# A change to a kernel

A Trainium2 kernel in raw Bass. Each change is traced through the code before it is run; then its result is given, and at the end why.

## The inputs

From the reference program:

~~~python
kernel_name = 'mk_gps_d2_gnn_r8_18c931'
~~~

The reference program's inputs, by name, type and shape:

~~~text
x: float32 [6250, 256]
src: int32 [100000]
dst: int32 [100000]
edge_weight: float32 [100000]
L0_gnn_W_l: float32 [256, 256]
L0_gnn_b_l: float32 [256]
L0_gnn_W_r: float32 [256, 256]
L0_gnn_b_r: float32 [256]
L0_gnn_att: float32 [8, 32]
L0_gnn_bias: float32 [256]
L0_mix_Wq: float32 [256, 256]
L0_mix_bq: float32 [256]
L0_mix_Wk: float32 [256, 256]
L0_mix_bk: float32 [256]
L0_mix_Wv: float32 [256, 256]
L0_mix_bv: float32 [256]
L0_mix_Wfc: float32 [256, 256]
L0_mix_bfc: float32 [256]
L0_ffn_Wg: float32 [256, 8]
L0_ffn_bg: float32 [8]
L0_ffn_W1: float32 [8, 256, 512]
L0_ffn_b1: float32 [8, 512]
L0_ffn_W2: float32 [8, 512, 256]
L0_ffn_b2: float32 [8, 256]
L1_gnn_W1: float32 [256, 64]
L1_gnn_b1: float32 [64]
L1_gnn_W2: float32 [64, 256]
L1_gnn_b2: float32 [256]
L1_mix_w_qkv: float32 [256, 768]
L1_mix_b_qkv: float32 [768]
L1_mix_kln_g: float32 [32]
L1_mix_kln_b: float32 [32]
L1_mix_vln_g: float32 [32]
L1_mix_vln_b: float32 [32]
L1_mix_w1: float32 [256, 256]
L1_mix_b1: float32 [256]
L1_mix_w2: float32 [256, 256]
L1_mix_b2: float32 [256]
L1_ffn_gate_w: float32 [256, 8]
L1_ffn_gate_b: float32 [8]
L1_ffn_w1: float32 [8, 256, 1024]
L1_ffn_b1: float32 [8, 1024]
L1_ffn_w2: float32 [8, 1024, 256]
L1_ffn_b2: float32 [8, 256]
~~~

## The kernel

This version passes the check below. Parts that the changes do not touch are left out, as marked.

~~~python
from contextlib import ExitStack
import numpy as np
import concourse.bass as bass
from concourse import mybir
ALU = mybir.AluOpType
ACT = mybir.ActivationFunctionType
AX = mybir.AxisListType
F32 = mybir.dt.float32
BF16 = mybir.dt.bfloat16
I32 = mybir.dt.int32
U32 = mybir.dt.uint32
P = 128
N = 6250
D = 256
E = 100000
# ... lines 16 to 18 left out
NB = (N + P - 1) // P
LAST = N - (NB - 1) * P
NP = NB * P
NT = (E + P - 1) // P
EP = NT * P
GS = 8
NG = (NT + NB - 1 + GS - 1) // GS
# ... lines 26 to 31 stand in the diff
CH = P // H
CS = NS // CH
CL = CS * P
# ... lines 35 to 37 left out
MH = 64
NE = 8
F0 = 512
T0 = (2 * N) // P + 1 + NE - 1
T0 += T0 % 2
F1 = 1024
CAP = -(-5 * N // (4 * NE))
# ... lines 45 to 50 stand in the diff
    def did(self, ins):
        ins.then_inc(self.sem, 1)
        self.n += 1
    def sync(self):
        self.eng.wait_ge(self.sem, self.base + self.n)
    def begin(self, per):
        self.first, self.per, self.n = self.base + self.n, per, 0
    def at(self, k):
        self.base, self.n = self.first + k * self.per, 0
    def end(self, steps):
        assert self.n == self.per, (self.n, self.per)
        self.base, self.n = self.first + steps * self.per, 0
def pipeline(eng, count, unroll, *stages):
    stages = [(stage + (count,))[0:3] for stage in stages]
    most = max(lag for lag, _, _ in stages)
    def emit(k):
        for lag, work, n in stages:
            if 0 <= k - lag < n:
                work(k - lag, (k - lag) % unroll, (k - lag) // unroll)
    first = -(-most // unroll) + 1
    last = min(n for _, _, n in stages) // unroll
    if last - first < 2:
        first = last = 0
    for k in range(first * unroll):
        emit(k)
    if last > first:
        with eng.Fori(first, last) as i:
            for j in range(unroll):
                for lag, work, _ in stages:
                    work(i * unroll + (j - lag), (j - lag) % unroll, i + (j - lag) // unroll)
    for k in range(last * unroll, count + most):
        emit(k)
def at_least(k, n):
    return not isinstance(k, int) or k >= n
# ... lines 85 to 90 left out
def edge_steps(nc, m, a):
    with ExitStack() as ctx:
        def sb(name, shape, dt=F32):
            return ctx.enter_context(nc.sbuf_tensor("es_" + name, shape, dt))
        def ps(name):
            return ctx.enter_context(nc.psum_tensor("es_" + name, [P, 512], F32))
        pads = sb("pads", [1, 2, EP - E], I32)
        padw = sb("padw", [1, EP - E])
        ends = sb("ends", [1, 2, NT], I32)
        endb = sb("endb", [1, 2, NT], I32)
        endf = sb("endf", [1, 2, NT])
        zero = sb("zero", [1, NT])
# ... lines 103 to 109 stand in the diff
        cnt = sb("cnt", [P, SJ])
        tsel = sb("tsel", [P, SJ])
        qsel = sb("qsel", [P, SJ])
        breal = sb("breal", [P, SJ])
        boff = sb("boff", [P, SJ])
# ... lines 115 to 120 stand in the diff
        fs = m.big0[:, SPAD:2 * SPAD].rearrange("p (j e) -> p j e", e=P)
        fd = m.big0[:, 2 * SPAD:3 * SPAD].rearrange("p (j e) -> p j e", e=P)
        fl = m.big0[:, 3 * SPAD:4 * SPAD].rearrange("p (j e) -> p j e", e=P)
        bank = [ps(f"bank{i}") for i in range(4)]
        copied, padset = m.sem("es_copied"), m.sem("es_padset")
        padded, endsin, planned = m.sem("es_padded"), m.sem("es_endsin"), m.sem("es_planned")
        spread, spreadback, ioted = m.sem("es_spread"), m.sem("es_spreadback"), m.sem("es_ioted")
        rowsin, stored, floats = m.sem("es_rowsin"), m.sem("es_stored"), m.sem("es_floats")
# ... lines 129 to 134 stand in the diff
        xpad, xin = m.sem("es_xpad"), m.sem("es_xin")
        with nc.Block() as block:
            @block.sync
            def _(sp):
                tiles = a["dst"][0:(NT - 1) * P].rearrange("(t e) -> e t", e=P)
                sp.dma_start(ends[:, 0, 0:NT - 1], tiles[0:1, :], allow_slow_non_contiguous=True).then_inc(endsin, 16)
                sp.dma_start(ends[:, 1, 0:NT - 1], tiles[P - 1:P, :], allow_slow_non_contiguous=True).then_inc(endsin, 16)
                sp.dma_start(ends[:, 0, NT - 1:NT], a["dst"][(NT - 1) * P:(NT - 1) * P + 1].rearrange("(a n) -> a n", a=1)).then_inc(endsin, 16)
                sp.dma_start(m.src_p[0:E].rearrange("(a n) -> a n", a=16), a["src"].rearrange("(a n) -> a n", a=16)).then_inc(copied, 16)
                sp.dma_start(m.dst_p[0:E].rearrange("(a n) -> a n", a=16), a["dst"].rearrange("(a n) -> a n", a=16)).then_inc(copied, 16)
                sp.dma_start(m.w_p[0:E].rearrange("(a n) -> a n", a=16), a["edge_weight"].rearrange("(a n) -> a n", a=16)).then_inc(copied, 16)
                sp.wait_ge(padset, 3)
# ... lines 147 to 159 stand in the diff
                for q in range(4):
                    lo, hi = q * (NB - 1) // 4, (q + 1) * (NB - 1) // 4
                    act.dma_start(x[:, lo:hi, :], a["x"][lo * P:hi * P, :].rearrange("(b p) d -> p b d", p=P)).then_inc(xin, 16)
# ... lines 163 to 165 left out
                for buf in (m.buf0_d, m.buf1_d):
                    rows = buf.shape[0] // P
                    for lo in range(0, rows, ZT):
                        hi = min(rows, lo + ZT)
                        act.dma_start(buf[lo * P:hi * P, :].rearrange("(p b) d -> p (b d)", p=P), zeros[:, 0:(hi - lo) * D]).then_inc(zeroed, 16)
                        n += 16
                act.wait_ge(zeroed, n)
            @block.gpsimd
            def _(pool):
# ... lines 175 to 180 left out
                nc.gpsimd.iota(tio[:, :], [[1, NT]], base=0, channel_multiplier=0,
                               allow_small_or_imprecise_dtypes=True).then_inc(ioted, 1)
                nc.gpsimd.iota(sval[:, :], [[P, SJ]], base=0, channel_multiplier=1,
                               allow_small_or_imprecise_dtypes=True).then_inc(ioted, 1)
                pool.wait_ge(planned, 1)
                pool.wait_ge(copied, 48)
                pool.wait_ge(padded, 48)
                for j in range(SJ):
                    at = bass.IndirectOffsetOnAxis(ap=tidx[:, j:j + 1], axis=0)
                    for rows, table in ((rs, m.src_p), (rd, m.dst_p), (rw, m.w_p)):
                        nc.gpsimd.indirect_dma_start(rows[:, j, :], None, table.rearrange("(t e) -> t e", e=P), at)\
                            .then_inc(rowsin, 16)
            @block.vector
# ... lines 194 to 199 stand in the diff
                nc.vector.memset(pads[:, 1, :], N).then_inc(padset, 1)
                nc.vector.memset(padw[:, :], 1.0).then_inc(padset, 1)
                c.did(nc.vector.memset(zero[:, :], 0.0))
# ... lines 203 to 223 left out
                for j in range(SJ):
                    c.did(nc.vector.tensor_scalar(junk[:, :], bc[:, 0, :], sval[:, j:j + 1], None, ALU.is_le, ALU.add,
                                                  accum_out=cnt[:, j:j + 1]))
                    c.sync()
                c.did(nc.vector.tensor_scalar(tsel[:, :], cnt[:, :], -1.0, None, ALU.add))
                c.sync()
                nc.vector.tensor_copy(tidx[:, :], tsel[:, :]).then_inc(planned, 1)
                for j in range(SJ):
                    c.did(nc.vector.scalar_tensor_tensor(junk[:, :], tio[:, :], tsel[:, j:j + 1], bc[:, 1, :],
                                                         ALU.is_equal, ALU.mult, accum_out=qsel[:, j:j + 1]))
                    c.sync()
                c.did(nc.vector.tensor_tensor(breal[:, :], qsel[:, :], sval[:, :], ALU.add))
                c.sync()
                c.did(nc.vector.tensor_scalar(boff[:, :], breal[:, :], float(P), None, ALU.mult))
# ... lines 238 to 243 stand in the diff
                dve.wait_ge(rowsin, 16 * 3 * SJ)
                nc.vector.tensor_copy(fd[:, :, :], rd[:, :, :]).then_inc(floats, 1)
                nc.vector.tensor_copy(fs[:, :, :], rs[:, :, :]).then_inc(floats, 1)
                dve.wait_ge(floats, 1)
# ... lines 248 to 257 stand in the diff
                for i in range(4):
                    last = nc.tensor.matmul(bank[i][:, 0:ndst], ones[:, :], row[:, i // 2, (i % 2) * ndst:(i % 2 + 1) * ndst],
# ... lines 260 to 268 stand in the diff
                        last = nc.tensor.transpose(bank[q % 4][:, i * P:(i + 1) * P], rows[:, 4 * (q % 2) + i, :], m.ident[:, :])
# ... lines 270 to 275 stand in the diff
    if which == 1:
        act.wait_ge(s_var, 1)
        nc.scalar.activation(m.tmp1[:, :], m.tmp0[:, :], ACT.Sqrt).then_inc(s_std, 1)
# ... lines 279 to 292 left out
def project_nodes(nc, m, a):
    with ExitStack() as ctx:
        def sb(name, shape, dt=F32):
            return ctx.enter_context(nc.sbuf_tensor("pn_" + name, shape, dt))
# ... lines 297 to 311 left out
        bank = [ctx.enter_context(nc.psum_tensor(f"pn_bank{i}", [P, 512], F32)) for i in range(8)]
# ... lines 313 to 316 left out
        s = {n: m.sem("pn_" + n) for n in names}
        xt_stored, xl_stored = [s["xtst0"], s["xtst1"]], [s["xlst0"], s["xlst1"]]
        with nc.Block() as block:
            @block.sync
            def _(sp):
# ... lines 322 to 326 left out
                for out, w in ((bcol[:, 0, :], "L0_gnn_b_l"), (bcol[:, 1, :], "L0_gnn_b_r")):
                    sp.dma_start(out, a[w].rearrange("(c p) -> p c", p=P), allow_slow_non_contiguous=True).then_inc(s["weights"], 16)
                sp.dma_start(attc[:, :], a["L0_gnn_att"].rearrange("h c -> (h c)").rearrange("(c p) -> p c", p=P), allow_slow_non_contiguous=True).then_inc(s["weights"], 16)
# ... lines 330 to 405 left out
            def _(pe):
# ... lines 407 to 424 left out
                def project(k, u, r):
# ... lines 426 to 433 left out
                def gram(k, u, r):
                    rows = LAST if isinstance(k, int) and k == NB - 1 else P
# ... lines 436 to 442 left out
def score_edges(nc, m, a):
    with ExitStack() as ctx:
        def sb(name, shape, dt=F32):
            return ctx.enter_context(nc.sbuf_tensor("se_" + name, shape, dt))
# ... lines 447 to 449 left out
        HS = GS // 2
        idx = sb("idx", [P, 4, HS], U32)
        xj = sb("xj", [P, 2, GS, LW])
        half_of = lambda u: xj[:, u // 2, (u % 2) * HS:(u % 2 + 1) * HS, :]
        oh, identb = sb("oh", [P, 2, GS, P], BF16), sb("identb", [P, P], BF16)
# ... lines 455 to 463 left out
        landed, stored = [s[f"xj{u}"] for u in range(4)], [s[f"st{u}"] for u in range(4)]
        key = m.big1[:, 0:CL]
        table = m.xl_d.rearrange("b p d -> (b p) d")
        with nc.Block() as block:
            @block.gpsimd
            def _(pool):
                def gather(h, u, r):
                    if at_least(h, 4):
                        pool.wait_ge(landed[u], 16 * HS * r)
                        pool.wait_ge(s["z_ready"], 2 * h - 6)
                        pool.wait_ge(stored[u], 16 * r)
                    nc.gpsimd.tensor_copy(idx[:, u, :], m.src[:, bass.ds(h * HS, HS)]).then_inc(s["indexed"], 1)
                    pool.wait_ge(s["indexed"], h + 1)
                    pool.sem_inc(s["issued"], 1)
                    for k in range(HS):
                        nc.gpsimd.indirect_dma_start(half_of(u)[:, k, :], None, table,
                                                     bass.IndirectOffsetOnAxis(ap=idx[:, u, k:k + 1], axis=0)).then_inc(landed[u], 16)
# ... lines 481 to 589 left out
def normalise_edges(nc, m, a):
    with ExitStack() as ctx:
        def sb(name, shape, dt=F32):
            return ctx.enter_context(nc.sbuf_tensor("ne_" + name, shape, dt))
# ... lines 594 to 596 left out
        rows = sb("rows", [1, 6, P])
        bank = [ctx.enter_context(nc.psum_tensor(f"ne_bank{i}", [P, 512], F32)) for i in range(4)]
# ... lines 599 to 672 left out
                    V.tensor_copy(v if forward else v[:, :, ::-1], hc(rows[:, 1, :])).then_inc(s["rows"], 1)
# ... lines 674 to 716 left out
def aggregate_edges(nc, m, a):
    with ExitStack() as ctx:
        def sb(name, shape, dt=F32):
            return ctx.enter_context(nc.sbuf_tensor("ae_" + name, shape, dt))
        v = sb("v", [P, 3, GS, AW])
        oh = sb("oh", [P, 2, GS, P])
        bank = [ctx.enter_context(nc.psum_tensor(f"ae_bank{i}", [P, 512], F32)) for i in range(8)]
# ... lines 724 to 727 left out
        landed = [s["in0"], s["in1"], s["in2"]]
# ... lines 729 to 735 left out
        with nc.Block() as block:
# ... lines 737 to 783 left out
                        V.tensor_tensor(to, to, bank[k][:, 0:AW], ALU.add).then_inc(s["added"], 1)
# ... lines 785 to 788 left out
            def _(pe):
                def total(g, w, r):
                    pe.wait_ge(s["oh_ready"], g + 1)
                    pe.wait_ge(s["ex_ready"], g + 1)
                    pe.wait_ge(s["low_ready"], g + 1)
                    for k in range(GS):
                        if k == LOW:
                            pe.wait_ge(s["high_ready"], g + 1)
                        if at_least(g, 1):
                            pe.wait_ge(s["added"], GS * (g - 1) + k + 1)
                        nc.tensor.matmul(bank[k][:, 0:AW], oh[:, w % 2, k, :], v[:, w % 3, k, :], start=True, stop=True)\
                            .then_inc(s["summed"], 1)
# ... lines 801 to 803 left out
def of_block(t, k):
    return t[:, bass.ds(k, 1), :].rearrange("p a d -> p (a d)")
# ... lines 806 to 824 left out
def finish_attention(nc, m, a):
    with ExitStack() as ctx:
        def sb(name, shape, dt=F32):
            return ctx.enter_context(nc.sbuf_tensor("fa_" + name, shape, dt))
# ... lines 829 to 839 left out
        bank = [ctx.enter_context(nc.psum_tensor(f"fa_bank{i}", [P, 512], F32)) for i in range(6)]
        s = {n: m.sem("fa_" + n) for n in ("weights masked sums_made sums_back a_made a_back kv_made t1_made t1_back m0_made m0_back x0 x1 x2 x3 xt0 xt1 xt2 xt3 xb_ready mixed "
                                           "ga_ready gb_ready res_ready sqrt_in sqrt chain stat").split()}
        x_in, xt_in = [s[f"x{u}"] for u in range(4)], [s[f"xt{u}"] for u in range(4)]
        with nc.Block() as block:
            @block.sync
            def _(sp):
# ... lines 847 to 850 left out
                sp.dma_start(bq[:, :], a["L0_mix_bq"].rearrange("(c p) -> p c", p=P), allow_slow_non_contiguous=True).then_inc(s["weights"], 16)
                sp.dma_start(bias[:, :], a["L0_gnn_bias"].partition_broadcast(P)).then_inc(s["weights"], 16)
                sp.dma_start(bfc[:, :], a["L0_mix_bfc"].partition_broadcast(P)).then_inc(s["weights"], 16)
                def load(k, u, r):
# ... lines 855 to 861 left out
                    sp.dma_start(xt[:, u, :], block_rows(m.xnt_d, k)).then_inc(xt_in[u], 16)
# ... lines 863 to 882 left out
            def _(dve):
# ... lines 884 to 934 left out
                def stats(k, u, r):
                    dve.wait_ge(s["res_ready"], k + 1)
                    V.bn_stats(of_block(m.st, k), m.acc[:, bass.ds(k, 1), 0:D].rearrange("p a d -> p (a d)")).then_inc(s["stat"], 1)
# ... lines 938 to 943 left out
            def _(pe):
# ... lines 945 to 976 left out
                def mix(k, u, r):
                    pe.wait_ge(xt_in[u], 16 * (r + 1))
# ... lines 979 to 985 left out
def top_one(V, c, m, score, mask, best, cand):
# ... lines 987 to 989 left out
    c.did(V.tensor_tensor(cand, score, best[:, :].unsqueeze(2).to_broadcast([P, NB, NE]), ALU.is_equal))
    c.sync()
    c.did(V.tensor_tensor(cand, cand, e8, ALU.mult))
    c.sync()
    c.did(V.tensor_reduce(m.tmp1[:, :], cand, AX.X, ALU.min))
# ... lines 995 to 997 left out
def route(nc, m, a, layer):
    with ExitStack() as ctx:
        def sb(name, shape, dt=F32):
            return ctx.enter_context(nc.sbuf_tensor(f"r{layer}_" + name, shape, dt))
        wg, bg = sb("wg", [P, KC, NE]), sb("bg", [P, NE])
# ... lines 1003 to 1010 stand in the diff
        sf = sb("sf", [P, 2, NB])
        disp = sb("disp", [P, 2, 7, D])
        didx = sb("didx", [P, 2, 2, 7], U32)
        bank = [ctx.enter_context(nc.psum_tensor(f"r{layer}_bank{i}", [P, 512], F32)) for i in range(8)]
        s = {n: m.sem(f"r{layer}_" + n) for n in ("weights masks var std xn_ready xt_made xt_ready g_made g_back counted "
                                                  "totals chain l_in exped slots d_ready indexed issued sent0 sent1 experts").split()}
# ... lines 1017 to 1022 left out
        with nc.Block() as block:
# ... lines 1024 to 1029 left out
            def _(pool):
                nc.gpsimd.memset(tri[:, :], 1.0).then_inc(s["masks"], 1)
                nc.gpsimd.memset(valid[:, :], 1.0).then_inc(s["masks"], 1)
                nc.gpsimd.memset(notfirst[:, :, :], 1.0).then_inc(s["masks"], 1)
# ... lines 1034 to 1043 left out
                def dispatch(g, u, r):
                    if at_least(g, 2):
                        pool.wait_ge(sent[u], 16 * 7 * pairs * r)
                    for e in range(pairs):
                        nc.gpsimd.tensor_copy(didx[:, u, e, :], m.slots[:, e, bass.ds(g * 7, 7)]).then_inc(s["indexed"], 1)
                    pool.wait_ge(s["d_ready"], 7 * g + 7)
                    pool.sem_inc(s["issued"], 1)
                    pool.wait_ge(s["indexed"], pairs * (g + 1))
                    pool.sem_inc(s["issued"], 1)
# ... lines 1053 to 1061 left out
            def _(dve):
# ... lines 1063 to 1071 left out
                def gate(k, u, r):
                    dve.wait_ge(s["g_made"], k + 1)
                    V.tensor_tensor(of_block(score, k), bank[4 + u % 2][:, 0:NE], bg[:, :], ALU.add).then_inc(s["g_back"], 1)
# ... lines 1075 to 1214 left out
def experts0(nc, m, a):
    with ExitStack() as ctx:
        def sb(name, shape, dt=F32):
            return ctx.enter_context(nc.sbuf_tensor("e0_" + name, shape, dt))
# ... lines 1219 to 1223 left out
        bank = [ctx.enter_context(nc.psum_tensor(f"e0_bank{i}", [P, 512], F32)) for i in range(8)]
# ... lines 1225 to 1228 left out
        with nc.Block() as block:
# ... lines 1230 to 1282 left out
            def _(pe):
# ... lines 1284 to 1291 left out
                def up(j, u, r):
# ... lines 1293 to 1310 left out
                def down(j, u, r):
# ... lines 1312 to 1322 left out
def combine_and_project(nc, m, a):
    with ExitStack() as ctx:
        def sb(name, shape, dt=F32):
            return ctx.enter_context(nc.sbuf_tensor("cp_" + name, shape, dt))
        G = 7
        NGR = NB // G
        idx = sb("idx", [P, 2, 2, G], U32)
# ... lines 1330 to 1332 left out
        bank = [ctx.enter_context(nc.psum_tensor(f"cp_bank{i}", [P, 512], F32)) for i in range(6)]
        s = {n: m.sem("cp_" + n) for n in ("indexed issued y0 y1 used stat chain weights var std xn_ready xt_made xt_ready "
# ... lines 1335 to 1338 left out
        with nc.Block() as block:
            @block.gpsimd
            def _(pool):
                def gather(g, u, r):
                    if at_least(g, 2):
                        pool.wait_ge(y_in[u], 16 * G * 2 * r)
                        pool.wait_ge(s["used"], g - 1)
                    for e in range(2):
                        nc.gpsimd.tensor_copy(idx[:, u, e, :], m.back[:, e, bass.ds(g * G, G)]).then_inc(s["indexed"], 1)
                    pool.wait_ge(s["indexed"], 2 * (g + 1))
                    pool.sem_inc(s["issued"], 1)
                    for i in range(G):
                        for e in range(2):
                            nc.gpsimd.indirect_dma_start(y[:, u, e, i, :], None, m.y0_d,
                                                         bass.IndirectOffsetOnAxis(ap=idx[:, u, e, i:i + 1], axis=0))\
                                .then_inc(y_in[u], 16)
                pipeline(pool, NGR, 2, (0, gather))
            @block.sync
            def _(sp):
                sp.dma_start(w1[:, :, :], a["L1_gnn_W1"].rearrange("(c p) n -> p c n", p=P)).then_inc(s["weights"], 16)
                def store(g, u, r):
# ... lines 1360 to 1362 left out
                    sp.dma_start(m.t_d[bass.ds(g * G, G)].rearrange("b p n -> p b n"), m.table[:, bass.ds(g * G, G), :])\
                        .then_inc(s["stored"], 16)
                pipeline(sp, NGR, 2, (0, store))
                sp.wait_ge(s["xt_stored"], 16 * NGR)
                sp.wait_ge(s["stored"], 16 * NGR)
# ... lines 1368 to 1427 left out
            def _(pe):
# ... lines 1429 to 1436 left out
                def project(g, i):
# ... lines 1438 to 1443 left out
                    for q in range(KC):
                        last = nc.tensor.matmul(bank[4 + i % 2][:, 0:MH], xt[:, i, q * P:(q + 1) * P], w1[:, q, :],
                                                start=(q == 0), stop=(q == KC - 1))
                    last.then_inc(s["h_made"], 1)
                def work(g, u, r):
                    for i in range(G + 2):
                        if i < G:
                            turn(g, i)
                        if i >= 2:
                            project(g, i - 2)
                pe.wait_ge(s["weights"], 16)
                pipeline(pe, NGR, 2, (0, work))
def convolve(nc, m, a, which):
    with ExitStack() as ctx:
# ... lines 1458 to 1468 stand in the diff
            wkv, bkv = sb("wkv", [P, KC, 2, H, HC]), sb("bkv", [P, 2, H, HC])
            wmean, bmean = sb("wmean", [P, KC, 2, H]), sb("bmean", [P, 2, H])
            kvb, sq = sb("kvb", [P, 2, H, HC]), sb("sq", [P, 2, H, HC])
            var, std, rstd = sb("var", [P, 2, H]), sb("std", [P, 2, H]), sb("rstd", [P, 2, H])
            kn, vn = sb("kn", [P, KC, P + 1]), sb("vn", [P, D])
            s.update({n: m.sem("v0_" + n) for n in ("chain centred kv_made kvb_ready squared summed16 var_ready std_ready rstd_ready "
                                                    "kn_ready kv_used").split()})
            mixed = s["kv_made"]
        else:
            w2, b2 = sb("w2", [P, KC, D]), sb("b2", [P, D])
            ht, xb = sb("ht", [P, KC, P]), sb("xb", [P, D])
            s.update({n: m.sem("v1_" + n) for n in "ht_made ht_ready out_made xn_ready xb_ready mixed res_ready".split()})
            mixed = s["ht_made"]
# ... lines 1482 to 1501 stand in the diff
                    w = a["L1_mix_w_qkv"].rearrange("(c p) (h t d) -> c t p h d", p=P, h=H, t=3)
                    b = a["L1_mix_b_qkv"].rearrange("(h t d) -> t h d", h=H, t=3)
                    for t in range(2):
# ... lines 1505 to 1510 left out
                def load(k, u, r):
                    if at_least(k, 1):
                        sp.wait_ge(mixed, k)
                    sp.dma_start(xt[:, :], block_rows(m.xnt_d, k)).then_inc(s["xt_in"], 16)
                pipeline(sp, NB, 1, (0, load))
            @block.vector
            def _(dve):
                V = nc.vector
                V.memset(m.agg[:, :, :], 0.0).then_inc(s["zeroed"], 1)
                dve.wait_ge(s["zeroed"], 1)
# ... lines 1521 to 1531 left out
                def one_hot(g, u):
                    if at_least(g, 2):
                        dve.wait_ge(s["summed"], g - 1)
                    V.tensor_tensor(oh[:, u, :, :], m.iota[:, :].unsqueeze(1).to_broadcast([P, GS, P]),
                                    m.dl[:, bass.ds(g * GS, GS)].unsqueeze(2).to_broadcast([P, GS, P]),
                                    ALU.is_equal).then_inc(s["oh_ready"], 1)
                def add(g, u):
                    dve.wait_ge(s["summed"], g + 1)
                    blocks = blocks_of(nc, m, mybir.EngineType.DVE, g * GS, GS)
                    for k in range(GS):
                        t = g * GS + k
                        if at_least(t, 1):
                            dve.wait_ge(s["added"], t)
                        V.tensor_tensor(of_block(m.agg, blocks[k]), of_block(m.agg, blocks[k]), bank[u][:, k * MH:(k + 1) * MH],
                                        ALU.add).then_inc(s["added"], 1)
# ... lines 1547 to 1595 left out
            def _(act):
# ... lines 1597 to 1613 left out
                if which == 0:
                    pipeline(act, NB, 1, (1, root), (0, square))
                else:
# ... lines 1617 to 1629 stand in the diff
                    pe.wait_ge(s["xt_in"], 16 * (k + 1))
                    if at_least(k, 1):
                        pe.wait_ge(s["kvb_ready"], k)
# ... lines 1633 to 1636 left out
                def sum_kv(k, u, r):
                    rows_ = LAST if isinstance(k, int) and k == NB - 1 else P
                    first, final = isinstance(k, int) and k == 0, isinstance(k, int) and k == NB - 1
# ... lines 1640 to 1646 left out
                def up(k, u, r):
                    pe.wait_ge(s["xt_in"], 16 * (k + 1))
# ... lines 1649 to 1655 left out
                def down(k, u, r):
                    pe.wait_ge(s["ht_ready"], k + 1)
                    if at_least(k, 1):
                        pe.wait_ge(s["mixed"], k)
# ... lines 1660 to 1672 stand in the diff
    with ExitStack() as ctx:
        def sb(name, shape, dt=F32):
            return ctx.enter_context(nc.sbuf_tensor("fm_" + name, shape, dt))
        b1row = sb("b1row", [P, MH])
# ... lines 1677 to 1681 left out
        s = {n: m.sem("fm_" + n) for n in "weights chain table stored kvt t_made t_back m_made".split()}
# ... lines 1683 to 1685 left out
        with nc.Block() as block:
            @block.sync
            def _(sp):
# ... lines 1689 to 1694 left out
                for h in range(P // HC):
                    o = slice(h * HC, (h + 1) * HC)
                    for out, v in ((vg, "L1_mix_vln_g"), (vb, "L1_mix_vln_b")):
                        sp.dma_start(out[o, :], a[v].rearrange("(p c) -> p c", c=1), allow_slow_non_contiguous=True).then_inc(s["weights"], 16)
                sp.dma_start(b1[:, :], a["L1_mix_b1"].rearrange("(c p) -> p c", p=P), allow_slow_non_contiguous=True).then_inc(s["weights"], 16)
                for h in range(H):
                    p0 = h * HC % P
                    sp.dma_start(bq[p0:p0 + HC, h * HC // P:h * HC // P + 1],
                                 a["L1_mix_b_qkv"][3 * h * HC:(3 * h + 1) * HC].rearrange("(p c) -> p c", c=1),
                                 allow_slow_non_contiguous=True).then_inc(s["weights"], 16)
                sp.wait_ge(s["table"], 1)
                sp.dma_start(m.t_d.rearrange("b p n -> p b n"), m.table[:, :, :]).then_inc(s["stored"], 16)
                sp.wait_ge(s["stored"], 16)
            @block.vector
            def _(dve):
# ... lines 1710 to 1733 left out
                V.scalar_tensor_tensor(m.table[:, :, :], m.agg[:, :, :], 0.0, dinv, ALU.max, ALU.mult).then_inc(s["table"], 1)
# ... lines 1735 to 1758 left out
def finish_convolution(nc, m, a):
    with ExitStack() as ctx:
        def sb(name, shape, dt=F32):
            return ctx.enter_context(nc.sbuf_tensor("fc_" + name, shape, dt))
        w2, ut, us = sb("w2", [MH + 1, D]), sb("ut", [MH + 1, 4, P]), sb("us", [P, 4, MH])
        bank = [ctx.enter_context(nc.psum_tensor(f"fc_bank{i}", [P, 512], F32)) for i in range(6)]
        s = {n: m.sem("fc_" + n) for n in "weights chain ones u_ready ut_made ut_ready made res_ready stat".split()}
        with nc.Block() as block:
            @block.sync
            def _(sp):
                sp.dma_start(w2[0:MH, :], a["L1_gnn_W2"]).then_inc(s["weights"], 16)
                sp.dma_start(w2[MH:MH + 1, :], a["L1_gnn_b2"].rearrange("(a n) -> a n", a=1)).then_inc(s["weights"], 16)
            @block.vector
            def _(dve):
                V, c = nc.vector, Chain(dve, s["chain"])
                V.memset(ut[MH:MH + 1, :, :], 1.0).then_inc(s["ones"], 1)
                c.did(V.tensor_tensor(m.agg[:, :, :], m.agg[:, :, :], m.table[:, :, :], ALU.add))
                c.sync()
                def scale(k, u, r):
                    if at_least(k, 4):
                        dve.wait_ge(s["ut_made"], k - 3)
                    V.tensor_scalar(us[:, u, :], of_block(m.agg, k), m.dinv[:, bass.ds(k, 1)], None, ALU.mult).then_inc(s["u_ready"], 1)
# ... lines 1781 to 1784 left out
                def stats(k, u, r):
                    dve.wait_ge(s["res_ready"], k + 1)
                    V.bn_stats(of_block(m.st, k), of_block(m.acc, k)[:, 0:D]).then_inc(s["stat"], 1)
                pipeline(dve, NB, 4, (0, scale), (5, finish), (6, stats))
            @block.scalar
            def _(act):
                def evacuate(k, u, r):
# ... lines 1792 to 1794 left out
                    nc.scalar.copy(ut[0:MH, u, :], bank[u][0:MH, 0:P]).then_inc(s["ut_ready"], 1)
                pipeline(act, NB, 4, (0, evacuate))
            @block.tensor
            def _(pe):
                def turn(k, u, r):
# ... lines 1800 to 1802 left out
                    nc.tensor.matmul(bank[u][0:MH, 0:P], us[:, u, :], m.ident[:, :], start=True, stop=True).then_inc(s["ut_made"], 1)
                def project(k, u, r):
# ... lines 1805 to 1819 left out
def experts1(nc, m, a):
    with ExitStack() as ctx:
        def sb(name, shape, dt=F32):
            return ctx.enter_context(nc.sbuf_tensor("e1_" + name, shape, dt))
# ... lines 1824 to 1832 left out
        bank = [ctx.enter_context(nc.psum_tensor(f"e1_bank{i}", [P, 512], F32)) for i in range(8)]
# ... lines 1834 to 1836 left out
        with nc.Block() as block:
            @block.sync
            def _(sp):
# ... lines 1840 to 1843 left out
                def load(j, v, r):
# ... lines 1845 to 1847 left out
                    if v % 2 == 0 and at_least(j, 4):
                        u, e = v // 2, 2 * r + v // 2
                        sp.wait_ge(s["down"], j - 2)
# ... lines 1851 to 1857 left out
            def _(dve):
# ... lines 1859 to 1869 left out
                def finish(j, v, r):
# ... lines 1871 to 1873 left out
                    for t in range(UT):
                        dve.wait_ge(s["y_made"], UT * j + t + 1)
                        V.tensor_tensor(y[:, t, :], y_ps[(UT * v + t) % 2][:, 0:D], of_block(b2, e), ALU.add).then_inc(s["y_ready"], 1)
# ... lines 1877 to 1879 left out
            def _(act):
                def relu(j, v, r):
                    if at_least(j, 1):
                        act.wait_ge(s["down"], j)
# ... lines 1884 to 1890 left out
            def _(pe):
# ... lines 1892 to 1899 left out
                def up(j, v, r):
# ... lines 1901 to 1911 left out
                def down(j, v, r):
# ... lines 1913 to 1921 left out
                    nc.tensor.transpose(xt_ps[0][0:1, 0:P], m.ident[:, 0:1], m.ident[:, :]).then_inc(s["down"], 1)
                pipeline(pe, NU, 4, (1, up), (0, turn), (1, down))
def combine_experts1(nc, m, a):
    with ExitStack() as ctx:
        def sb(name, shape, dt=F32):
            return ctx.enter_context(nc.sbuf_tensor("c1_" + name, shape, dt))
        G = 7
        NGR = NB // G
        idx = sb("idx", [P, 2, G], U32)
        y = sb("y", [P, 2, G, D])
        consts, bad = sb("consts", [P, 3]), sb("bad", [P, 3, G, D], mybir.dt.uint8)
        s = {n: m.sem("c1_" + n) for n in "indexed issued y0 y1 used chain out0 out1".split()}
        y_in, out_done = [s["y0"], s["y1"]], [s["out0"], s["out1"]]
        with nc.Block() as block:
            @block.gpsimd
            def _(pool):
                def gather(g, u, r):
                    if at_least(g, 2):
                        pool.wait_ge(y_in[u], 16 * G * r)
                        pool.wait_ge(s["used"], g - 1)
                        pool.wait_ge(out_done[u], 16 * r)
                    nc.gpsimd.tensor_copy(idx[:, u, :], m.back[:, 0, bass.ds(g * G, G)]).then_inc(s["indexed"], 1)
                    pool.wait_ge(s["indexed"], g + 1)
                    pool.sem_inc(s["issued"], 1)
                    for i in range(G):
                        nc.gpsimd.indirect_dma_start(y[:, u, i, :], None, m.y1_d,
                                                     bass.IndirectOffsetOnAxis(ap=idx[:, u, i:i + 1], axis=0)).then_inc(y_in[u], 16)
                pipeline(pool, NGR, 2, (0, gather))
            @block.vector
            def _(dve):
# ... lines 1952 to 1957 left out
                def combine(g, u, r):
# ... lines 1959 to 1966 left out
                    for i in range(3):
                        c.sync()
                        dve.sem_inc(s["issued"], 1)
# ... lines 1970 to 1987 left out
def memory(nc, ctx):
    m = Chip()
    def sb(name, shape, dt=F32):
        return ctx.enter_context(nc.sbuf_tensor(name, shape, dt))
    def dram(name, shape, dt=F32):
        return nc.dram_tensor(name, shape, dt).ap()
    m.live = []
    def sem(name):
        m.live.append(nc.alloc_semaphore(name=name))
        return m.live[-1]
    m.sem = sem
    m.src_p, m.dst_p, m.w_p = dram("src_p", [EP], I32), dram("dst_p", [EP], I32), dram("w_p", [EP])
# ... lines 2000 to 2008 stand in the diff
    m.slots, m.back, m.etab = sb("slots", [P, 2, NB], U32), sb("back", [P, 2, NB], U32), sb("etab", [1, T0], I32)
    m.xj_d = dram("xj_d", [2 * NG, P, GS // 2 * LW])
    m.ex = sb("ex", [P, NS * H])
# ... lines 2012 to 2017 left out
    m.notfirst = gram[:, 0:NE * NB].rearrange("p (e b) -> p e b", e=NE)
    m.t_d = dram("t_d", [NB, P, MH])
    m.m2, m.c2 = sb("m2", [P, KC, D]), sb("c2", [P, KC])
    m.big0, m.big1 = sb("big0", [P, 2 * CL]), sb("big1", [P, 2 * CL + 8])
    m.table = m.big0[:, 0:NB * MH].rearrange("p (b n) -> p b n", n=MH)
# ... lines 2023 to 2041 left out
        for which in range(2):
# ... lines 2043 to 2069 left out
~~~

## The check

Each version is built for the chip and then run in the instruction-level simulator with its race detector on. The run must end, and the outputs must be finite and agree with the reference within bounds. A version can fail by a data race, a semaphore race, a deadlock, NaN or inf, wrong values, a read of memory that it has not written, or a refusal by the build. The simulator fills memory that was never written with NaN and refuses most reads of bytes that still belong to an earlier tile.

## Change 1, to the kernel above

~~~diff
--- before.py
+++ after.py
@@ -26,6 +26,9 @@
 NG += NG % 2
 NS = NG * GS
 SJ = (NS + P - 1) // P
+TJ = (NT + P - 1) // P
+TG = (NT + GS - 1) // GS
+RING = 96
 SPAD = SJ * P
 LW = D + H
 AW = D + H + 2
@@ -45,6 +48,7 @@
 CT = (CAP + P - 1) // P
 FMAX = 3.4028234e38
 assert NS % CH == 0 and LAST < P and NB % 7 == 0
+assert RING % GS == 0 and 2 * NB * NE <= NS and 2 * NB * MH + RING * MH <= 2 * CL and TG == 2 * NB and NG > TG
 class Chain:
     def __init__(self, eng, sem):
         self.eng, self.sem, self.base, self.n, self.first = eng, sem, 0, 0, 0
@@ -103,7 +107,7 @@
         inc = sb("inc", [1, NT])
         row = sb("row", [1, 2, NT])
         ones = sb("ones", [1, P])
-        bc = sb("bc", [P, 2, NT])
+        bc = m.big0[:, 5 * SPAD:5 * SPAD + 2 * NT].rearrange("p (a t) -> p a t", a=2)
         tio = m.ex[:, 0:NT]
         junk = m.ex[:, NT:2 * NT]
         sval = sb("sval", [P, SJ])
@@ -115,6 +119,9 @@
         bcl = sb("bcl", [P, SJ])
         bint = sb("bint", [P, SJ], I32)
         tidx = sb("tidx", [P, SJ], U32)
+        ssel, sint = sb("ssel", [P, SJ]), sb("sint", [P, SJ], I32)
+        ts = sb("ts", [P, TJ, P], I32)
+        tsf = m.big0[:, 4 * SPAD:4 * SPAD + TJ * P].rearrange("p (j e) -> p j e", e=P)
         rs = sb("rs", [P, SJ, P], I32)
         rd = sb("rd", [P, SJ, P], I32)
         rw = m.big0[:, 0:SPAD].rearrange("p (j e) -> p j e", e=P)
@@ -129,6 +136,7 @@
         turned, turnedback, chain = m.sem("es_turned"), m.sem("es_turnedback"), m.sem("es_chain")
         identset = m.sem("es_identset")
         zeroset, zeroed = m.sem("es_zeroset"), m.sem("es_zeroed")
+        tilesin, tilesf = m.sem("es_tilesin"), m.sem("es_tilesf")
         ndst, ZT = NT // 2, 16
         zeros = m.ex[:, 2 * NT:2 * NT + ZT * D]
         x = m.big1[:, 0:NB * D].rearrange("p (b d) -> p b d", d=D)
@@ -147,13 +155,20 @@
                 sp.dma_start(m.src_p[E:EP].rearrange("(a n) -> a n", a=1), pads[:, 0, :]).then_inc(padded, 16)
                 sp.dma_start(m.dst_p[E:EP].rearrange("(a n) -> a n", a=1), pads[:, 1, :]).then_inc(padded, 16)
                 sp.dma_start(m.w_p[E:EP].rearrange("(a n) -> a n", a=1), padw[:, :]).then_inc(padded, 16)
+                sp.wait_ge(copied, 48)
+                sp.wait_ge(padded, 48)
+                sp.dma_start(ts[:, 0:TJ - 1, :], m.src_p[0:(TJ - 1) * P * P].rearrange("(j p e) -> p j e", p=P, e=P)).then_inc(tilesin, 16)
+                sp.dma_start(ts[0:NT - (TJ - 1) * P, TJ - 1, :], m.src_p[(TJ - 1) * P * P:EP].rearrange("(p e) -> p e", e=P)).then_inc(tilesin, 16)
                 sp.wait_ge(planned, 2)
                 sp.dma_start(m.btab_d.rearrange("(j p) -> p j", p=P), bint[:, :], allow_slow_non_contiguous=True).then_inc(stored, 16)
                 sp.wait_ge(floats, 1)
                 sp.dma_start(m.key_d.rearrange("(j p) e -> p j e", p=P), fd[:, :, :]).then_inc(stored, 16)
-                sp.wait_ge(stored, 32)
-                sp.dma_start(m.btab[:, :], m.btab_d.rearrange("(a n) -> a n", a=1)).then_inc(stored, 16)
+                sp.wait_ge(planned, 3)
+                sp.dma_start(m.stab_d.rearrange("(j p) -> p j", p=P), sint[:, :], allow_slow_non_contiguous=True).then_inc(stored, 16)
                 sp.wait_ge(stored, 48)
+                sp.dma_start(m.btab, m.btab_d[0:NS].rearrange("(a n) -> a n", a=1)).then_inc(stored, 16)
+                sp.dma_start(m.stab, m.stab_d[0:NS].rearrange("(a n) -> a n", a=1)).then_inc(stored, 16)
+                sp.wait_ge(stored, 80)
             @block.scalar
             def _(act):
                 act.wait_ge(xpad, 1)
@@ -194,6 +209,7 @@
             def _(dve):
                 c = Chain(dve, chain)
                 nc.vector.memset(zeros, 0.0).then_inc(zeroset, 1)
+                nc.vector.memset(tsf[:, TJ - 1, :], 0.0).then_inc(tilesf, 1)
                 nc.vector.memset(x[:, NB - 1, :], 0.0).then_inc(xpad, 1)
                 c.did(nc.vector.memset(ends[:, 1, NT - 1:NT], N))
                 nc.vector.memset(pads[:, 0, :], 0).then_inc(padset, 1)
@@ -238,6 +254,18 @@
                 c.did(nc.vector.tensor_scalar(bcl[:, :], breal[:, :], float(NB - 1), None, ALU.min))
                 c.sync()
                 nc.vector.tensor_copy(bint[:, :], bcl[:, :]).then_inc(planned, 1)
+                c.did(nc.vector.tensor_copy(ssel[:, :], tsel[:, :]))
+                for i in range(1, -(-NT // RING)):
+                    c.sync()
+                    c.did(nc.vector.tensor_scalar(cnt[:, :], tsel[:, :], float(i * RING), float(-RING), ALU.is_ge, ALU.mult))
+                    c.sync()
+                    c.did(nc.vector.tensor_tensor(ssel[:, :], ssel[:, :], cnt[:, :], ALU.add))
+                c.sync()
+                nc.vector.tensor_copy(sint[:, :], ssel[:, :]).then_inc(planned, 1)
+                dve.wait_ge(tilesin, 32)
+                dve.wait_ge(tilesf, 1)
+                nc.vector.tensor_copy(tsf[:, 0:TJ - 1, :], ts[:, 0:TJ - 1, :]).then_inc(tilesf, 1)
+                nc.vector.tensor_copy(tsf[0:NT - (TJ - 1) * P, TJ - 1, :], ts[0:NT - (TJ - 1) * P, TJ - 1, :]).then_inc(tilesf, 1)
                 dve.wait_ge(xin, 16 * 5)
                 for b in range(NB):
                     nc.vector.bn_stats(m.st[:, b, :], x[:, b, :])
@@ -248,10 +276,11 @@
                 for j in range(SJ):
                     ins = nc.vector.tensor_scalar(fl[:, j, :], fd[:, j, :], boff[:, j:j + 1], None, ALU.subtract)
                 ins.then_inc(floats, 1)
-                for q, (out, w) in enumerate(((m.src, 4), (m.src, 3), (m.dl, 4), (m.dl, 3), (m.w, 4), (m.w, 3))):
+                for q, (out, w) in enumerate(((m.src, 4), (m.src, 3), (m.dl, 4), (m.dl, 3), (m.w, 4), (m.w, 3), (m.srct, 4), (m.srct, 3))):
                     dve.wait_ge(turned, q + 1)
                     o = 4 * P * (q % 2)
-                    nc.vector.tensor_copy(out[:, o:o + w * P], bank[q % 4][:, 0:w * P]).then_inc(turnedback, 1)
+                    w = min(w * P, (NT if q >= 6 else NS) - o)
+                    nc.vector.tensor_copy(out[:, o:o + w], bank[q % 4][:, 0:w]).then_inc(turnedback, 1)
             @block.tensor
             def _(pe):
                 pe.wait_ge(spread, 1)
@@ -260,9 +289,10 @@
                                             start=True, stop=True)
                 last.then_inc(spreadback, 1)
                 pe.wait_ge(floats, 3)
+                pe.wait_ge(tilesf, 3)
                 pe.wait_ge(ioted, 4)
-                for q in range(6):
-                    rows = (fs, fl, rw)[q // 2]
+                for q in range(8):
+                    rows = (fs, fl, rw, tsf)[q // 2]
                     if q >= 4:
                         pe.wait_ge(turnedback, q - 3)
                     for i in range(4 if q % 2 == 0 else SJ - 4):
@@ -270,6 +300,8 @@
                     last.then_inc(turned, 1)
 def blocks_of(nc, m, engine, step, n):
     return nc.values_load_multi_w_load_instructions(m.btab[0:1, bass.ds(step, n)], engines=(engine,), min_val=0, max_val=NB - 1)[1]
+def slots_of(nc, m, engine, step, n):
+    return nc.values_load_multi_w_load_instructions(m.stab[0:1, bass.ds(step, n)], engines=(engine,), min_val=0, max_val=RING - 1)[1]
 def experts_of(nc, m, engine, tile, n):
     return nc.values_load_multi_w_load_instructions(m.etab[0:1, bass.ds(tile, n)], engines=(engine,), min_val=0, max_val=NE - 1)[1]
 def finish_stats(dve, act, which, nc, m, st, c, s_var, s_std):
@@ -1003,8 +1035,9 @@
         xn, xt = sb("xn", [P, 4, D]), sb("xt", [P, 4, D])
         score = sb("score", [P, NB, NE])
         mask1, mask2, both = sb("mask1", [P, NB, NE]), sb("mask2", [P, NB, NE]), sb("both", [P, NB, NE])
-        cand, tot, incl = sb("cand", [P, NB, NE]), sb("tot", [P, NE, NB]), sb("incl", [P, NE, NB])
-        slot, notfirst = sb("slot", [P, NB, NE]), m.notfirst
+        tot, incl, notfirst = sb("tot", [P, NE, NB]), sb("incl", [P, NE, NB]), m.notfirst
+        cand = m.w[:, 0:NB * NE].rearrange("p (b e) -> p b e", e=NE)
+        slot = m.w[:, NB * NE:2 * NB * NE].rearrange("p (b e) -> p b e", e=NE)
         valid, best, tri = sb("valid", [P, NB]), sb("best", [P, NB]), sb("tri", [P, P])
         base, tiles, tint = sb("base", [P, NE]), sb("tiles", [P, NE]), sb("tint", [P, NE], I32)
         trow = sb("trow", [1, T0])
@@ -1458,11 +1491,11 @@
         def sb(name, shape, dt=F32):
             return ctx.enter_context(nc.sbuf_tensor(f"v{which}_" + name, shape, dt))
         NR = NG // 2
-        idx, rows = sb("idx", [P, 4, GS], U32), sb("rows", [P, 2, GS, MH])
+        rows = m.big0[:, 2 * NB * MH:2 * NB * MH + RING * MH].rearrange("p (r n) -> p r n", n=MH)
         oh = sb("oh", [P, 2, GS, P])
         xt = sb("xt", [P, D])
         bank = [ctx.enter_context(nc.psum_tensor(f"v{which}_bank{i}", [P, 512], F32)) for i in range(8)]
-        s = {n: m.sem(f"v{which}_" + n) for n in "indexed issued in0 in1 oh_ready summed added zeroed xt_in weights".split()}
+        s = {n: m.sem(f"v{which}_" + n) for n in "in0 in1 oh_ready summed added zeroed xt_in weights".split()}
         landed = [s["in0"], s["in1"]]
         table = m.t_d.rearrange("b p n -> (b p) n")
         if which == 0:
@@ -1482,20 +1515,14 @@
         with nc.Block() as block:
             @block.gpsimd
             def _(pool):
-                def copy_indices(g, w, r):
-                    if at_least(g, 4):
-                        pool.wait_ge(landed[w % 2], 16 * GS * (2 * r + w // 2 - 1))
-                    nc.gpsimd.tensor_copy(idx[:, w, :], m.src[:, bass.ds(g * GS, GS)]).then_inc(s["indexed"], 1)
-                def gather(g, w, r):
-                    u = w % 2
-                    if at_least(g, 2):
-                        pool.wait_ge(s["summed"], g - 1)
-                    pool.wait_ge(s["indexed"], g + 1)
-                    pool.sem_inc(s["issued"], 1)
-                    for k in range(GS):
-                        nc.gpsimd.indirect_dma_start(rows[:, u, k, :], None, table,
-                                                     bass.IndirectOffsetOnAxis(ap=idx[:, w, k:k + 1], axis=0)).then_inc(landed[u], 16)
-                pipeline(pool, NG, 4, (0, copy_indices), (1, gather))
+                for g in range(TG):
+                    if g >= 2:
+                        pool.wait_ge(landed[g % 2], 16 * GS * (g // 2))
+                    if g + NB // GS + 2 > RING // GS:
+                        pool.wait_ge(s["summed"], g + NB // GS + 2 - RING // GS)
+                    for t in range(g * GS, min((g + 1) * GS, NT)):
+                        nc.gpsimd.indirect_dma_start(rows[:, t % RING, :], None, table,
+                                                     bass.IndirectOffsetOnAxis(ap=m.srct[:, t:t + 1], axis=0)).then_inc(landed[g % 2], 16)
             @block.sync
             def _(sp):
                 if which == 0:
@@ -1617,13 +1644,21 @@
                     pipeline(act, NB, 1, (0, gelu))
             @block.tensor
             def _(pe):
+                def arrived(k, u, r):
+                    pe.wait_ge(landed[0], 16 * GS * (k + 1))
+                def arrived_odd(k, u, r):
+                    pe.wait_ge(landed[1], 16 * GS * (k + 1))
+                def total_odd(k, u, r):
+                    if isinstance(k, int) and k == NB - 1:
+                        pe.wait_ge(landed[1], 16 * (GS * k + NT - (TG - 1) * GS))
+                    total(2 * k + 1, 1)
                 def total(g, u):
                     pe.wait_ge(s["oh_ready"], g + 1)
-                    pe.wait_ge(landed[u], 16 * GS * ((g - u) // 2 + 1))
                     if at_least(g, 2):
                         pe.wait_ge(s["added"], GS * (g - 1))
+                    at = slots_of(nc, m, mybir.EngineType.PE, g * GS, GS)
                     for k in range(GS):
-                        last = nc.tensor.matmul(bank[u][:, k * MH:(k + 1) * MH], oh[:, u, k, :], rows[:, u, k, :],
+                        last = nc.tensor.matmul(bank[u][:, k * MH:(k + 1) * MH], oh[:, u, k, :], of_block(rows, at[k]),
                                                 start=True, stop=True)
                     last.then_inc(s["summed"], 1)
                 def project(k, u, r):
@@ -1660,13 +1695,13 @@
                     for q in range(KC):
                         last = nc.tensor.matmul(bank[3][:, 0:D], ht[:, q, :], w2[:, q, :], start=(q == 0), stop=(q == KC - 1))
                     last.then_inc(s["out_made"], 1)
-                even, odd = (0, lambda k, u, r: total(2 * k, 0)), (0, lambda k, u, r: total(2 * k + 1, 1))
+                even, odd = (0, lambda k, u, r: total(2 * k, 0)), (0, total_odd)
                 if which == 0:
                     pe.wait_ge(s["centred"], 1)
-                    pipeline(pe, NR, 1, even, (2, sum_kv, NB), (0, project, NB), odd)
+                    pipeline(pe, NR, 1, (0, arrived, NB), even, (2, sum_kv, NB), (0, project, NB), (0, arrived_odd, NB - 1), odd)
                 else:
                     pe.wait_ge(s["weights"], 32)
-                    pipeline(pe, NR, 1, even, (1, down, NB), (0, up, NB), odd)
+                    pipeline(pe, NR, 1, (0, arrived, NB), even, (1, down, NB), (0, up, NB), (0, arrived_odd, NB - 1), odd)
         if which == 0:
             fold_mixer(nc, m, a, bank)
 def fold_mixer(nc, m, a, bank):
@@ -2000,9 +2035,12 @@
     m.btab_d, m.key_d = dram("btab_d", [SPAD], I32), dram("key_d", [SPAD, P])
     m.xnt_d, m.xl_d = dram("xnt_d", [NB, P, D]), dram("xl_d", [NB, P, LW])
     m.ident, m.iota, m.ones = sb("ident", [P, P]), sb("iota", [P, P]), sb("ones", [P, P])
-    m.btab = sb("btab", [1, SPAD], I32)
-    m.src, m.dl = sb("src_steps", [P, SPAD], U32), sb("dl_steps", [P, SPAD])
-    m.w = sb("w_steps", [P, SPAD])
+    tabs = sb("tabs", [2, NS], I32)
+    m.btab, m.stab = tabs[0:1, :], tabs[1:2, :]
+    m.src, m.dl = sb("src_steps", [P, NS], U32), sb("dl_steps", [P, NS])
+    m.w = sb("w_steps", [P, NS])
+    m.srct = sb("src_tiles", [P, NT], U32)
+    m.stab_d = dram("stab_d", [SPAD], I32)
     m.buf0_d, m.y0_d = dram("buf0_d", [T0 * P, D]), dram("y0_d", [T0 * P, D])
     m.buf1_d, m.y1_d = dram("buf1_d", [NE * CT * P, D]), dram("y1_d", [NE * CT * P, D])
     m.dinv, m.prob, m.st, m.e8 = sb("dinv", [P, NB]), sb("prob", [P, NB]), sb("st", [P, NB, 6]), sb("e8", [P, NE])
~~~

### Trace

1. Hunks in order.
- Constants `TJ`, `TG`, `RING = 96`, and one assert over `big0` and `m.w`.
- `bc` moves from its own tensor to `m.big0[5*SPAD:]`. New `ssel`, `sint`, `ts`, `tsf` (in `big0`) and semaphores `tilesin`, `tilesf`.
- SP loads `ts` from `src_p`, stores `stab_d`, and loads `btab` and `stab`; `stored` now ends at 80.
- DVE zeroes the last `tsf` plane, computes tile mod 96 into `sint`, converts `ts`, and evacuates 8 transposes, with `m.srct` new.
- PE makes 8 transpose groups over four banks. `slots_of` is new.
- `route`: `cand` and `slot` move into `m.w`.
- `convolve`: `rows` becomes a 96-slot ring in `big0`; `idx`, `indexed`, `issued` go. Pool gathers each tile once, unrolled. PE gets `arrived`, `arrived_odd`, `total_odd` and register-selected slots.
- `memory`: tables shrink from `SPAD` to `NS`; `tabs`, `srct`, `stab_d` are new.

2. Numbers. N=6250 gives NB=49 and LAST=106. NT=782, EP=100096, NG=(782+49-1+7)//8=104 and NS=832, so SJ=7 and SPAD=896. TJ=7, TG=98=2*49, 104>98 and 96%8=0. `zeros` ends at column 1564+4096=5660 of `m.ex` with width 832*H, so H=4 (3328) is too narrow and H=8 (6656) fits. With H=8, CH=16, CS=52, CL=6656 and `big0` has 13312 columns. The assert needs 6272+6144=12416≤13312 and 784≤832. All terms hold.

3. Do the `big0` views of `edge_steps` overlap? `rw`, `fs`, `fd`, `fl` take 0..3584, `tsf` 3584..4480, `bc` 4480..6044. They are disjoint, and `x` is in `big1`.

4. Tile load. SP waits `copied` 48 and `padded` 48, which are the full totals of three DMAs each, so every byte of `src_p` has landed. The first DMA moves 6*16384 elements. The second moves `src_p[98304:100096]`, 1792=14*128, into `ts[0:14, 6, :]`. Rows 14..127 of plane 6 of `ts` stay unwritten; does anything read them? DVE copies only `ts[0:14, 6, :]`, and the rest of `tsf` plane 6 comes from the memset. The memset increments `tilesf`, and `dve.wait_ge(tilesf, 1)` stands before the copies, so the overlapping writes are ordered. PE waits `tilesf` 3, which both copies must reach. Closed.

5. SP/DVE cycle? SP issues the `ts` loads before waiting `planned` 2. DVE increments `planned` for `tidx`, `bint`, `sint`, and only then waits `tilesin` 32. SP then waits `floats` 1, which comes after Pool's gathers; those need `planned` 1, `copied` and `padded`. No wait points back. `stored` is 16*3=48 before the reads of `btab_d` and `stab_d`, then 80 at the end.

6. Modulo. `ssel` starts as `tsel`; i runs 1..8 since ceil(782/96)=9. Each trip writes `cnt` as -96 where `tsel` ≥ 96i, syncs, adds, and the next trip syncs before rewriting `cnt`. The old reader of `cnt` was the `tsel` instruction, already synced. Tile 781 gives 781-768=13; tile 96 gives 0. Values lie in 0..95, inside `max_val=RING - 1`. The Trainium skill says a DVE read-after-write needs a semaphore; `c.sync()` before each dependent instruction supplies it, the one before `sint` included.

7. Transposes. Groups 6 and 7 use banks 2 and 3. PE waits `turnedback` 3 and 4, the copies out of groups 2 and 3. Widths: for q=1, min(384, 320)=320; for q=7, min(384, 270)=270; for q=6, 512. All fit NS or NT. Column 128j+p of `srct` holds tile 128j+p with edge e on partition e, which is what `table` "(b p) n" is indexed by. Padding sources are 0, a valid row. All 782 columns are written.

8. `route` in `m.w`. Both views are float32, 392 columns each, disjoint. Is the edge weight wanted after layer 0's route? The printed `one_hot`, `add` and `total` in `convolve` use `m.dl` and `rows`, not `m.w`. Uses in left-out lines cannot be judged; none is printed. Inside `route` the views behave as the former tensors.

9. Gather rate. Group g waits for `landed[g%2]` ≥ 128*(g//2), so at most one group per parity is in flight and the count cannot be filled by a later group. g=0,1: no wait. g=5: `summed` ≥ 5+6+2-12=1. g=50: `summed` ≥ 46. g=97: six tiles, `summed` ≥ 93.

10. Ring overwrite: can group g hit a slot still to be read? It reuses slots of tiles 8(g-12)..8(g-12)+7. Sorted destinations add at most 48 extra steps, so tile T is last used at step T+48. For T=8g-89 that is step 8g-41, in step group g-6, whose end is `summed` ≥ g-5. The wait is g-4, one group stronger. Example g=12: tile 7 is last used by step 55, group 6, needing 7; the wait is 8. `summed` rides on the last matmul, and the Trainium skill states that matmuls complete in program order. Trailing steps repeat tile 781 in slot 13, which nothing overwrites after tile 781 is gathered. Write-after-write against group g-12 is closed by the `landed` wait.

11. Arrival: does each total wait for its tiles? Step s uses tile ≤ s. `total(2k)` needs gather groups ≤ 2k: `arrived(k)` covers the even ones and `arrived_odd(k-1)` the odd ones below. `total(2k+1)` has `arrived_odd(k)`. At k=48, `total_odd` waits 16*(384+782-776)=16*390=6240, and Pool gives 48*128+6*16=6240. Groups 98..103 use only landed tiles.

12. Pipeline shape. `last` is now min(52, 49, 48)=48, so the device loop ends at k=47 and k=48 is an integer trip; the `isinstance` test in `total_odd` therefore fires. For `which == 0`, `first`=3 and the tail runs 48..53: `sum_kv(48)` at k=50, `project(48)` at 48. For `which == 1`, `first`=2. No stage is lost.

13. Cycle through Pool? Gather g needs total(g-5), which needs gather g-5 at most. PE never waits on something Pool has queued behind that wait. DVE's `one_hot` and `add` keep their counts, and bank reuse keeps `added` ≥ 8*(g-1).

14. Removed block: `indexed` ordered the index copy before the DMA; the index is now `m.srct`, written in an earlier block and never rewritten, at a static column. The `issued` increments go too; `edge_steps` issues indirect DMAs straight after three waits with `tidx`, likewise static, so nothing printed requires the increment. At most 16 gathers are outstanding, as before.

15. Operands. The matmul's moving operand is `of_block(rows, at[k])`, [128, 64] at a register offset in SBUF, with partitions from dim 0. `m.stab` lies on partition 1 of `tabs`, written there by DMA and read by a register load. The Trainium skill does not say whether such a load is restricted to partition 0. This stays a residual risk.

16. Who owns `big0[6272:12416]` in `convolve`? `m.table` ends at 3136, and the assert reserves another 3136. The definition of `m.agg` is left out, so no conflict is shown.

17. Space. Persistent change: +3128 for `srct`, -768 for three tables, -256 for `btab`/`stab`, net +2104 bytes. `edge_steps` loses 6256 and gains 3640; `route` loses 3136; `convolve` loses 4224. The other phases grow by 2104, and their totals cannot be formed.

18. Weighing. No ordering gap, wrong index or uncovered read was found. The riskiest new access is Pool overwriting a ring slot, closed by `pool.wait_ge(s["summed"], g + NB // GS + 2 - RING // GS)`. Remaining doubts are the partition-1 register load, space in untouched phases and unseen users of `m.w` or `big0`. The forecast is a pass.

Verdict before the run: it passes the check (chance of passing: 77 in 100).

### Result

The version passed the check. It also gave the right result on a Trainium2 chip.

## Why change 1 passed

A near version deadlocked:

~~~text
DeadlockException: Deadlock detected!
simulate(): machine quiescent with 5 timeline(s) still parked — deadlock:
  The program has branches, so an instruction said to be still to come may never run.
  Core 0: PE is stuck at I-17117 (RegisterAlu, just before kernel.py:304): v0_in1 (Sem101) is 6240 and must be >= 6272. Everything found on this core that adds to it has run; PL I-13962 (DMACopy, kernel.py:1524) is the last in program order.
[cut]
~~~

From that version to this one:

~~~diff
--- before.py
+++ after.py
@@ -1648,8 +1648,9 @@
                     pe.wait_ge(landed[0], 16 * GS * (k + 1))
                 def arrived_odd(k, u, r):
+                    pe.wait_ge(landed[1], 16 * GS * (k + 1))
+                def total_odd(k, u, r):
                     if isinstance(k, int) and k == NB - 1:
                         pe.wait_ge(landed[1], 16 * (GS * k + NT - (TG - 1) * GS))
-                    else:
-                        pe.wait_ge(landed[1], 16 * GS * (k + 1))
+                    total(2 * k + 1, 1)
                 def total(g, u):
                     pe.wait_ge(s["oh_ready"], g + 1)
@@ -1695,11 +1696,11 @@
                         last = nc.tensor.matmul(bank[3][:, 0:D], ht[:, q, :], w2[:, q, :], start=(q == 0), stop=(q == KC - 1))
                     last.then_inc(s["out_made"], 1)
-                even, odd = (0, lambda k, u, r: total(2 * k, 0)), (0, lambda k, u, r: total(2 * k + 1, 1))
+                even, odd = (0, lambda k, u, r: total(2 * k, 0)), (0, total_odd)
                 if which == 0:
                     pe.wait_ge(s["centred"], 1)
-                    pipeline(pe, NR, 1, (0, arrived, NB), even, (2, sum_kv, NB), (0, project, NB), (0, arrived_odd, NB), odd)
+                    pipeline(pe, NR, 1, (0, arrived, NB), even, (2, sum_kv, NB), (0, project, NB), (0, arrived_odd, NB - 1), odd)
                 else:
                     pe.wait_ge(s["weights"], 32)
-                    pipeline(pe, NR, 1, (0, arrived, NB), even, (1, down, NB), (0, up, NB), (0, arrived_odd, NB), odd)
+                    pipeline(pe, NR, 1, (0, arrived, NB), even, (1, down, NB), (0, up, NB), (0, arrived_odd, NB - 1), odd)
         if which == 0:
             fold_mixer(nc, m, a, bank)
~~~

The easiest place to break is the last gather group. Pool issues `range(g * GS, min((g + 1) * GS, NT))`, so group 97 has 6 gathers and odd arrivals end at 16*(8*48+6)=6240. A full-group wait at k=48 would want 16*8*49=6272.

`total_odd` asks for 6240 there, but only if `isinstance(k, int)` holds. The rule comes from the code: `pipeline` takes `last = min(n for _, _, n in stages) // unroll`, and inside `Fori` the k is no Python integer. With `(0, arrived_odd, NB - 1)` the minimum is 48, the device loop ends at k=47, and k=48 is emitted as an integer.

In the near version `arrived_odd` ran NB trips, so `last` was 49 and k=48 fell inside the loop. The integer test was false there, and the `else` wait wanted 6272. The message says so: `v0_in1` "is 6240 and must be >= 6272", with everything found that adds to it already run.

Ring reuse is the other risk. Group g's last reused slot is last read by step group g-6, given at most 48 extra steps, and Pool waits for `summed` g-4, one group more than needed.

The trace in hindsight. The forecast was right. Steps 11 and 12 decided it: they found the 6240 total and that `last` is 48, so that the integer branch fires at k=48, which is what the near version lacked. Step 18 ranked ring overwrite as the riskiest access instead; that count also holds.



The pass settles for this version, in the simulator and on the chip run, the doubts of steps 8, 15, 16 and 17: `m.w` reuse, the register load from partition 1, the `big0` region and space. Steps 8 and 16 rested on left-out lines; step 10's bound of 48 extra steps rests on left-out planning lines, with `NG` as support.

To carry over. When a short last group is handled by an `isinstance(k, int)` branch in a stage of such a pipeline, compute the loop's end from the smallest stage count and check that this k is emitted outside the device loop.
